# A change to a kernel

A Trainium2 kernel in raw Bass. Each change is traced through the code before it is run; then its result is given, and at the end why.

## The inputs

From the reference program:

~~~python
kernel_name = 'mk_vit_tower_d1_tok_img1024_r4_b50127'
~~~

The reference program's inputs, by name, type and shape:

~~~text
x: float32 [64, 3, 96, 96]
L0_tok_W: float32 [256, 768]
L0_tok_b: float32 [256]
L0_tok_class_token: float32 [1, 1, 256]
L0_tok_pos_embedding: float32 [1, 37, 256]
L0_attn_Wq: float32 [256, 256]
L0_attn_bq: float32 [256]
L0_attn_Wk: float32 [256, 256]
L0_attn_bk: float32 [256]
L0_attn_Wv: float32 [256, 256]
L0_attn_bv: float32 [256]
L0_attn_Wo: float32 [256, 256]
L0_attn_bo: float32 [256]
L0_attn_R: float32 [16, 16]
L0_ffn_rms_w: float32 [256]
L0_ffn_gate_w: float32 [8, 256]
L0_ffn_W1: float32 [8, 256, 1024]
L0_ffn_b1: float32 [8, 1024]
L0_ffn_W2: float32 [8, 1024, 256]
L0_ffn_b2: float32 [8, 256]
~~~

## The kernel

This version passes the check below. Parts that the changes do not touch are left out, as marked.

~~~python
from contextlib import ExitStack
import concourse.bass as bass
from concourse import mybir
F32 = mybir.dt.float32
F32R = mybir.dt.float32r
I32 = mybir.dt.int32
ALU = mybir.AluOpType
ACT = mybir.ActivationFunctionType
AX = mybir.AxisListType
P = 128
IMGS, N = 64, 37
T = IMGS * N
NT = -(-T // P)
D = 256
KD = D // P
PIX = 768
KP = PIX // P
HD = 16
GI = 8
NG = IMGS // GI
GC = GI * N
SL = 64
NE, FF = 8, 1024
KF = FF // P
KS = KF // 2
NS = (T + NE * (P - 1)) // P
LN_EPS, RMS_EPS, Z_EPS = 1e-5, 1e-6, 1e-8
KB = 1024
def pipeline(eng, n, skew, body, first=None, by=2, start=0):
    lo = first or (skew + 1 + by) // by * by
    hi = n // by * by
    for i in range(start, lo):
        body(i, i % by)
    with eng.Fori(lo // by, hi // by) as j:
        for u in range(by):
            body(by * j + u, u)
    for i in range(hi, n + skew):
        body(i, i % by)
def inside(i, n):
    return not isinstance(i, int) or 0 <= i < n
def after(eng, sem, count):
    if not isinstance(count, int) or count > 0:
        eng.wait_ge(sem, count)
def settle(eng, sem, count, settled, value):
    if not isinstance(count, int):
        eng.wait_ge(settled, value)
    eng.wait_ge(sem, count)
def vit_kernel(nc, xin, w_all, Rm, tok_b, cls_tok, pos, small_d, bo, W1, b1, W2, b2, consts, ids, out):
    with ExitStack() as ctx:
        def at(name, shape, dt, offset):
            return nc.alloc_sbuf_tensor_at(name, shape, dt, offset=offset)
        def sem(name):
            return ctx.enter_context(nc.semaphore(name))
        arena_bytes = 212832
        base = -(-nc.sbuf_base // 32) * 32
        ctx.enter_context(nc.sbuf_tensor("arena", [P, arena_bytes // 4], F32))
        class Region:
            def __init__(self, start, end):
                self.at, self.end = start, end
            def put(self, name, shape, dt):
                size = 4
                for s in shape[1:]:
                    size *= s
                size = -(-size // 32) * 32
                t = at(name, shape, dt, base + self.at)
                self.at += size
                assert self.at <= self.end, (name, self.at, self.end)
                return t
        EB = 4 * (KD * FF + KF * D)
        wff = at("wff", [P, NE, KD * FF + KF * D], F32, base)
        WEMB = KP * D
        WQKV = 3 * KD * D
        top0 = NE * EB
        low = Region(0, 2 * EB)
        wemb_hi = low.put("wemb_hi", [P, KP, D], F32R)
        wemb_lo = low.put("wemb_lo", [P, KP, D], F32R)
        x_raw = [low.put(f"x_raw{p}", [P, KP + 1, P], F32) for p in range(2)]
        x_hi = [low.put(f"x_hi{p}", [P, KP + 1, P], F32R) for p in range(2)]
        xhat = [low.put(f"xhat{p}", [P, D], F32) for p in range(2)]
        mid = Region(2 * EB, 5 * EB)
        xn_hi = mid.put("xn_hi", [P, KD, NT * P], F32R)
        xn_lo = mid.put("xn_lo", [P, KD, NT * P], F32R)
        vt1 = mid.put("vt1", [P, KD, GI, SL], F32)
        s_sb = mid.put("s_sb", [P, KD, GC], F32)
        late1 = Region(6 * EB, top0)
        w_raw = late1.put("w_raw", [P, WEMB + WQKV + KD * D], F32)
        x_lo = [late1.put(f"x_lo{p}", [P, KP, P], F32R) for p in range(2)]
        x_raw += [late1.put(f"x_raw{p}", [P, KP + 1, P], F32) for p in range(2, 4)]
        tab_raw = late1.put("tab_raw", [P, D], F32)
        tab_add = late1.put("tab_add", [P, D], F32)
        tab = late1.put("tab", [P, D], F32R)
        tab_tmp = late1.put("tab_tmp", [P, D], F32R)
        late2 = Region(6 * EB, top0)
        outT = late2.put("outT", [P, KD, NT * P], F32)
        kv_sb = late2.put("kv_sb", [P, 2, 2, 4 * P], F32)
        vt = [late2.put("vt0", [P, KD, GI, SL], F32), vt1]
        top = Region(top0, arena_bytes)
        cst = top.put("cst", [P, 5 * P + 2], F32)
        ident, mask = cst[:, 0:P], cst[:, P:2 * P]
        upper, ones = cst[:, 2 * P:3 * P], cst[:, 3 * P:4 * P]
        iota = cst[:, 4 * P:5 * P]
        valid = cst[:, 5 * P:5 * P + 1]
        id1 = top.put("id1", [P, NT], F32)
        small = top.put("small", [P, (3 + 1 + NE) * KD], F32)
        b_c = small[:, 0:3 * KD].rearrange("p (a k) -> p a k", k=KD)
        rms_c = small[:, 3 * KD:4 * KD]
        gate_sb = small[:, 4 * KD:].rearrange("p (k e) -> p k e", k=KD)
        b1_c = top.put("b1_c", [P, NE, KF], F32)
        eps_ln = top.put("eps_ln", [P, 1], F32)
        eps_n = top.put("eps_n", [P, 1], F32)
        eps_z = top.put("eps_z", [P, 1], F32)
        gate_rms = top.put("gate_rms", [P, KD, NE], F32)
        upper_r = top.put("upper_r", [P, P], F32R)
        unit = top.put("unit", [P, NE * NT], F32)
        mr = top.put("mr", [P, NT, 2], F32)
        std = top.put("std", [P, 2], F32)
        rstd = top.put("rstd", [P, 2], F32)
        mvt = [top.put(f"mvt{p}", [P, 2], F32) for p in range(2)]
        bn = [top.put(f"bn{p}", [P, 6], F32) for p in range(2)]
        gidx = top.put("gidx", [P, NS], I32)
        sidx = top.put("sidx", [P, NS], I32)
        slot_score = top.put("slot_score", [P, NS], F32)
        gi = [top.put(f"gi{p}", [P, 1], I32) for p in range(2)]
        si = [top.put(f"si{p}", [P, 1], I32) for p in range(2)]
        spare = top.put("spare", [P, 1], F32)
        e_tile = top.put("e_tile", [P, NS], I32)
        t19_0 = top.put("t19_0", [P, NT], F32)
        t19_1 = top.put("t19_1", [P, NT], F32)
        t19_2 = top.put("t19_2", [P, NT], F32)
        h_start = top.at
        h_tok = top.put("h_tok", [P, NT, D], F32)
        bias_start = top.at
        w1_s = [top.put(f"w1_s{p}", [P, KD, FF], F32) for p in range(2)]
        w2_hi = [top.put(f"w2_hi{p}", [P, KS, D], F32R) for p in range(2)]
        w2_lo = [top.put(f"w2_lo{p}", [P, KS, D], F32R) for p in range(2)]
        b2_bc = top.put("b2_bc", [P, NE, D], F32)
        work_start = top.at
        ph2 = Region(bias_start, work_start)
        wq_hi = ph2.put("wq_hi", [P, 3, KD, D], F32R)
        wq_lo = ph2.put("wq_lo", [P, 3, KD, D], F32R)
        blk = ph2.put("blk", [P, P], F32)
        r_hi = ph2.put("r_hi", [P, P], F32R)
        r_lo = ph2.put("r_lo", [P, P], F32R)
        q_hi = ph2.put("q_hi", [P, KD, GC], F32R)
        q_lo = ph2.put("q_lo", [P, KD, GC], F32R)
        k_hi = ph2.put("k_hi", [P, KD, GC], F32R)
        k_lo = ph2.put("k_lo", [P, KD, GC], F32R)
        kp = [ph2.put(f"kp{p}", [P, KD, GI, SL], F32) for p in range(2)]
        s_q = ph2.put("s_q", [P, KD, GC], F32)
        work = Region(work_start, arena_bytes)
        wo_hi = work.put("wo_hi", [P, KD, D], F32R)
        wo_lo = work.put("wo_lo", [P, KD, D], F32R)
        bo_split = work.put("bo_split", [P, D], F32R)
        ones_r = work.put("ones_r", [P, P], F32R)
        work2 = Region(work.at, arena_bytes)
        rbd_raw = ph2.put("rbd_raw", [P, P], F32)
        bo_raw = work2.put("bo_raw", [P, D], F32)
        bo_tmp = work2.put("bo_tmp", [P, D], F32R)
        kv_t = [work2.put(f"kv_t{r}", [P, 4 * P], F32) for r in range(2)]
        qp = [work2.put("qp0", [P, KD, GC], F32), mid.put("qp1", [P, KD, GC], F32)]
        s_k = ph2.put("s_k", [P, KD, GC], F32)
        work3 = Region(work.at, arena_bytes)
        oh = [(ph2 if p < 2 else work3).put(f"oh{p}", [P, KD, P], F32R) for p in range(4)]
        ol = [(ph2 if p < 2 else work3).put(f"ol{p}", [P, KD, P], F32R) for p in range(4)]
        late3 = Region(6 * EB + 4 * KD * NT * P, top0)
        g_tok = [late3.put(f"g_tok{p}", [P, D], F32) for p in range(2)]
        gT = [late3.put(f"gT{p}", [P, KD, P], F32) for p in range(2)]
        R = NE * NT
        rw = Region(work_start, arena_bytes)
        sp_hot = rw.put("sp_hot", [P, NT, P], F32R)
        rr = Region(h_start, bias_start)
        first_max = rw.put("first_max", [P, NE, NT], F32)
        onehot = rw.put("onehot", [P, NE, NT], F32R)
        rt1 = rw.put("rt1", [P, NE, NT], F32)
        rt2 = rw.put("rt2", [P, NE, NT], F32)
        tot = rw.put("tot", [P, NE, NT], F32)
        mx = rw.put("mx", [P, NT], F32)
        t19 = [t19_0, t19_1, t19_2] + [rw.put(f"t19_{i}", [P, NT], F32) for i in range(3, 6)]
        slot_i = rw.put("slot_i", [P, NT], I32)
        st_i = rw.put("st_i", [P, NT], I32)
        sp_i = rw.put("sp_i", [P, NT], I32)
        t8 = [rw.put(f"t8_{i}", [P, NE], F32) for i in range(6)]
        t8i = rw.put("t8i", [P, NE], I32)
        t26 = [rw.put(f"t26_{i}", [P, NS], F32) for i in range(3)]
        cmp26 = rw.put("cmp26", [P, NS, NE], F32)
        st_hot = rr.put("st_hot", [P, NT, NS], F32)
        sc_hi = rw.put("sc_hi", [P, NT], F32R)
        payload = rr.put("payload", [P, NT, 3, NS], F32R)
        ffn_a, ffn_b = Region(h_start, bias_start), Region(work_start, arena_bytes)
        act_f = [ffn_a.put(f"act_f{p}", [P, KF, P], F32) for p in range(2)]
        act_hi = [ffn_a.put(f"act_hi{p}", [P, KS, P], F32R) for p in range(2)]
        act_lo = [ffn_b.put(f"act_lo{p}", [P, KS, P], F32R) for p in range(2)]
        xT = [ffn_b.put(f"xT{p}", [P, KD, P], F32) for p in range(2)]
        row = [ffn_b.put(f"row{p}", [P, D + 2], F32) for p in range(2)]
        h2c = [ffn_b.put(f"h2c{p}", [P, D], F32) for p in range(2)]
        x_sb = ffn_b.put("x_sb", [P, D], F32)
        o_sb = ffn_b.put("o_sb", [P, D], F32)
        bank = [ctx.enter_context(nc.psum_tensor(f"bank{i}", [P, 2, 512], F32)) for i in range(4)]
        def bk(i):
            return bank[i // 2][:, i % 2, :]
        rows_d = nc.dram_tensor("rows_scratch", [NT * P, D + 2], F32).ap()
        out_rows = out.rearrange("b n d -> (b n) d")
        s = {}
        for name in (
            "w_in0 w_in1 w_rest_in tab_in cst_in zeroed w_emb_hi w_emb_lo w_hi w_split tab_sum tab_hi tab_done blk_done rbd_zero r_in "
            "x_in0 x_in1 x_in2 x_in3 x_hi_ready x_lo_ready emb_half emb_mm h_ready bn_done var_ready std_ready rstd_ready xhat_ready "
            "xhat_T xn_hi_ready xn_lo_ready tail_zero bo_hi bo_ready "
            "v_mm q_mm k_mm v_ready q_hi_ready q_lo_ready sq_ready k_hi_ready k_lo_ready sk_ready fq_mm fk_mm "
            "qp_ready kp_ready pair_T pair_ready kv_mm kv_ready z_ready s_mm o_mm s_copied out_ready "
            "oh_ready ol_ready wo_mm h2_bn h2_mv h2_std h2_rstd h2_kept mr_saved g_ready h2_saved gate_done gT_mm gT_ready logits_mm "
            "rt rt_act rt_pe st_hot_ready hot_ready hot_mm payload_ready payload_pool gather_table tables "
            "wff_in bias_in "
            "gi_ready si_ready row_in0 row_in1 x_ready row_copied x_T xT_ready w1_a w1_b w2_hi_ready w2_lo_ready s1_mm pre_act act_ready act_hi_ready act_lo_ready s2_mm b2_added o_ready "
            "o_saved"
        ).split():
            s[name] = sem(name)
        S = type("S", (), s)
        x_in = [S.x_in0, S.x_in1, S.x_in2, S.x_in3]
        row_in = [S.row_in0, S.row_in1]
        block = ctx.enter_context(nc.Block())
        PIECES = {NT - 3: 2, NT - 2: 0, NT - 1: 1, NT: 3}
        def piece(wq, wo, c):
            return wq[:, c, :, :].rearrange("p k d -> p (k d)") if c < 3 else wo[:].rearrange("p k d -> p (k d)")
        CST = 16 * 6
        WO_BANK = (0, 1, 5, 6)
        W2S = KD * FF + (KF - KS) * D
        HB = KP // 2
        @block.sync
        def _(sp):
            def load_x(i, p):
                after(sp, S.x_lo_ready, 2 * (i - 3))
                sp.dma_start(x_raw[p][:], xin[bass.ds(i, 1)].rearrange("a p k t -> (a p) k t")
                             if not isinstance(i, int) else xin[i]).then_inc(x_in[p], 16)
            wh = HB * D
            sp.dma_start(w_raw[:, 0:wh], w_all[:, 0:wh]).then_inc(S.w_in0, 16)
            load_x(0, 0)
            sp.dma_start(w_raw[:, wh:WEMB], w_all[:, wh:WEMB]).then_inc(S.w_in1, 16)
            for o in (0, 64):
                sp.dma_start(tab_raw[o:o + N, :], pos[0]).then_inc(S.tab_in, 16)
                sp.dma_start(tab_add[o:o + 1, :], cls_tok[0]).then_inc(S.tab_in, 16)
                sp.dma_start(tab_add[o + 1:o + N, :], tok_b[None, :].broadcast_to([N - 1, D])).then_inc(S.tab_in, 16)
            load_x(1, 1)
            load_x(2, 2)
            sp.dma_start(cst[:], consts).then_inc(S.cst_in, 16)
            load_x(3, 3)
            sp.dma_start(small[:], small_d).then_inc(S.cst_in, 16)
            sp.dma_start(id1[:], ids).then_inc(S.cst_in, 16)
            sp.dma_start(b1_c[:], b1).then_inc(S.cst_in, 16)
            for o in (0, 64):
                sp.dma_start(bo_raw[o:o + 1, :], bo[None, :]).then_inc(S.cst_in, 16)
            sp.dma_start(w_raw[:, WEMB:], w_all[:, WEMB:]).then_inc(S.w_rest_in, 16)
            sp.wait_ge(S.rbd_zero, 1)
            for h in range(P // HD):
                sp.dma_start(rbd_raw[h * HD:(h + 1) * HD, h * HD:(h + 1) * HD], Rm).then_inc(S.r_in, 16)
            with sp.Fori(1, NT // 4) as j:
                for p in range(4):
                    load_x(4 * j + p, p)
            for i in range(NT // 4 * 4, NT):
                load_x(i, i % 4)
            def load_expert(e, done):
                sp.dma_start(wff[:, e, 0:KD * FF].rearrange("p (k f) -> p k f", k=KD),
                             W1[e].rearrange("(k p) f -> p k f", p=P)).then_inc(done, 16)
                sp.dma_start(wff[:, e, KD * FF:].rearrange("p (k d) -> p k d", k=KF),
                             W2[e].rearrange("(k p) d -> p k d", p=P)).then_inc(done, 16)
            sp.wait_ge(S.xn_lo_ready, NT)
            load_expert(0, S.wff_in)
            load_expert(1, S.wff_in)
            load_expert(5, S.wff_in)
            sp.wait_ge(S.out_ready, NG)
            for e in range(2, 5):
                load_expert(e, S.wff_in)
            for c in range(5):
                i, n = 4 * c, min(4, NT - 4 * c)
                sp.wait_ge(S.h2_kept, i + n)
                sp.dma_start(rows_d[i * P:(i + n) * P, 0:D].rearrange("(i p) d -> p i d", p=P),
                             h_tok[:, i:i + n, :]).then_inc(S.h2_saved, 16)
            sp.wait_ge(S.g_ready, NT)
            sp.dma_start(rows_d[:, D:].rearrange("(i p) d -> p i d", p=P), mr[:]).then_inc(S.mr_saved, 16)
            sp.dma_start(b2_bc[:], b2[None].broadcast_to([P, NE, D])).then_inc(S.bias_in, 16)
            sp.wait_ge(S.logits_mm, NT)
            for e in range(6, NE):
                load_expert(e, S.wff_in)
        @block.gpsimd
        def _(pool):
            nc.gpsimd.memset(rbd_raw[:], 0.0).then_inc(S.rbd_zero, 1)
            for p in range(2):
                nc.gpsimd.memset(kp[p][:, :, :, N:], 0.0).then_inc(S.zeroed, 1)
            nc.gpsimd.memset(vt[1][:, :, :, N:], 0.0).then_inc(S.zeroed, 1)
            nc.gpsimd.memset(eps_ln[:], LN_EPS).then_inc(S.zeroed, 1)
            nc.gpsimd.memset(eps_n[:], RMS_EPS * LN_EPS)
            nc.gpsimd.memset(spare[:], 0.0)
            nc.gpsimd.memset(unit[:], 1.0)
            nc.gpsimd.memset(eps_z[:], Z_EPS).then_inc(S.zeroed, 1)
            def body(i, p):
                for h in range(2):
                    settle(pool, S.x_hi_ready, 2 * i + h + 1, S.cst_in, CST)
                    after(pool, S.emb_mm if h else S.emb_half, i - 1)
                    ks = slice(h * HB, h * HB + HB)
                    nc.gpsimd.tensor_tensor(x_lo[p % 2][:, ks, :], x_raw[p][:, ks, :], x_hi[p % 2][:, ks, :].bitcast(F32),
                                            ALU.subtract).then_inc(S.x_lo_ready, 1)
            pipeline(pool, NT, 0, body, by=4)
            pool.wait_ge(S.xn_lo_ready, NT)
            nc.gpsimd.memset(vt[0][:, :, :, N:], 0.0).then_inc(S.tail_zero, 1)
            nc.gpsimd.memset(outT[:, :, T:], 0.0).then_inc(S.tail_zero, 1)
            def low_out(i, p):
                settle(pool, S.oh_ready, i + 1, S.cst_in, CST)
                after(pool, S.wo_mm, i - 3)
                nc.gpsimd.tensor_tensor(ol[p][:], outT[:, :, bass.ds(i * P, P)], oh[p][:].bitcast(F32),
                                        ALU.subtract).then_inc(S.ol_ready, 1)
            pipeline(pool, NT, 0, low_out, by=4)
            pool.wait_ge(S.st_hot_ready, 1)
            for c, val in ((0, id1[:]), (2, t19_2[:])):
                nc.gpsimd.tensor_tensor(payload[:, :, c, :], st_hot[:], val[:, :, None].broadcast_to([P, NT, NS]),
                                        ALU.mult).then_inc(S.payload_pool, 1)
            pool.wait_ge(S.h2_saved, 16 * 5)
            pool.wait_ge(S.mr_saved, 16)
            def gather(t, p):
                pool.wait_ge(S.gather_table, 1)
                after(pool, S.x_ready, t - 1)
                after(pool, S.row_copied, t - 1)
                after(pool, row_in[p], 16 * (t // 2))
                nc.gpsimd.tensor_copy(gi[p][:], gidx[:, bass.ds(t, 1)]).then_inc(S.gi_ready, 1)
                pool.wait_ge(S.gi_ready, t + 1)
                nc.gpsimd.tensor_tensor(spare[:], spare[:], spare[:], ALU.add)
                nc.gpsimd.indirect_dma_start(
                    row[p][:], None, rows_d, bass.IndirectOffsetOnAxis(ap=gi[p][:, 0:1], axis=0)
                ).then_inc(row_in[p], 16)
            def scatter(t, p):
                if isinstance(t, int):
                    pool.wait_ge(S.tables, 1)
                settle(pool, S.o_ready, t + 1, S.tables, 1)
                after(pool, S.o_saved, 16 * t)
                nc.gpsimd.tensor_copy(si[p][:], sidx[:, bass.ds(t, 1)]).then_inc(S.si_ready, 1)
                pool.wait_ge(S.si_ready, t + 1)
                nc.gpsimd.tensor_tensor(spare[:], spare[:], spare[:], ALU.add)
                nc.gpsimd.indirect_dma_start(
                    out_rows, bass.IndirectOffsetOnAxis(ap=si[p][:, 0:1], axis=0), o_sb[:], None,
                    bounds_check=T - 1, oob_is_err=False).then_inc(S.o_saved, 16)
            def body4(t, p):
                if inside(t, NS):
                    gather(t, p)
                if inside(t - 2, NS):
                    settle(pool, S.act_hi_ready, t - 2 + 1, S.gather_table, 1)
                    after(pool, S.s2_mm, t - 2 - 1)
                    nc.gpsimd.tensor_tensor(act_lo[p][:], act_f[p][:, KF - KS:, :], act_hi[p][:].bitcast(F32),
                                            ALU.subtract).then_inc(S.act_lo_ready, 1)
                if inside(t - 3, NS):
                    scatter(t - 3, 1 - p)
            pipeline(pool, NS, 3, body4)
            pool.wait_ge(S.o_saved, 16 * NS)
        @block.scalar
        def _(act):
            def w_half(h):
                act.wait_ge(S.w_in1 if h else S.w_in0, 16)
                nc.scalar.copy(wemb_hi[:, h * HB:(h + 1) * HB, :].rearrange("p k d -> p (k d)"),
                               w_raw[:, h * HB * D:(h + 1) * HB * D]).then_inc(S.w_emb_hi, 1)
            w_half(0)
            def body(i, p):
                if inside(i, NT):
                    act.wait_ge(x_in[p], 16 * (i // 4 + 1))
                    for h in range(2):
                        after(act, S.emb_mm if h else S.emb_half, i - 1)
                        ks = slice(HB, KP + 1) if h else slice(0, HB)
                        nc.scalar.copy(x_hi[p % 2][:, ks, :], x_raw[p][:, ks, :]).then_inc(S.x_hi_ready, 1)
                    if isinstance(i, int) and i == 0:
                        w_half(1)
                    if isinstance(i, int) and i == 1:
                        act.wait_ge(S.zeroed, 5)
                j = i - 2
                if inside(j, NT):
                    act.wait_ge(S.var_ready, j + 1)
                    nc.scalar.activation(std[:, p % 2:p % 2 + 1], mvt[p % 2][:, 1:2], ACT.Sqrt,
                                         bias=eps_ln[:, 0:1]).then_inc(S.std_ready, 1)
                j = i - 3
                if inside(j, NT):
                    act.wait_ge(S.xhat_T, j + 1)
                    nc.scalar.copy(xn_hi[:, :, bass.ds(j * P, P)],
                                   bk(3 - p % 2)[:, 0:D].rearrange("p (k t) -> p k t", k=KD)).then_inc(S.xn_hi_ready, 1)
                if isinstance(i, int) and i in PIECES:
                    act.wait_ge(S.w_rest_in, 16)
                    c = PIECES[i]
                    nc.scalar.copy(piece(wq_hi, wo_hi, c), w_raw[:, WEMB + c * KD * D:WEMB + (c + 1) * KD * D]).then_inc(S.w_hi, 1)
                    if c == 3:
                        act.wait_ge(S.r_in, 16 * (P // HD))
                        nc.scalar.mul(r_hi[:], rbd_raw[:], 0.25).then_inc(S.w_hi, 1)
            pipeline(act, NT, 3, body, 4, 4)
            def proj(g, mm, pair, hi, hi_ready, sq, sq_ready, bias_row, free):
                act.wait_ge(mm, g + 1)
                after(act, free, g)
                for m in range(KD):
                    ins = nc.scalar.activation(hi[:, m, :], bank[pair][:, m, 0:GC], ACT.Identity,
                                               bias=b_c[:, bias_row, m:m + 1])
                ins.then_inc(hi_ready, 1)
                for m in range(KD):
                    ins = nc.scalar.activation(sq[:, m, :], bank[pair][:, m, 0:GC], ACT.Square,
                                               bias=b_c[:, bias_row, m:m + 1])
                ins.then_inc(sq_ready, 1)
            def pairs(g, js):
                for j in js:
                    act.wait_ge(S.pair_T, 4 * g + j + 1)
                    after(act, S.kv_mm, 4 * g + j - 1)
                    nc.scalar.copy(kv_t[j % 2][:], bk(6 + j % 2)).then_inc(S.pair_ready, 1)
            def residual(i, p):
                q = p % 2
# ... lines 405 to 452 left out
            act.wait_ge(S.rt, 3)
            nc.scalar.activation(rt2[:], rt1[:], ACT.Exp).then_inc(S.rt_act, 1)
            def body4(i, p):
                q = 1 - p
# ... lines 457 to 467 left out
                def silu(t):
                    if inside(t, NS):
                        act.wait_ge(S.pre_act, t + 1)
                        nc.scalar.activation(act_f[p][:], act_f[p][:], ACT.Silu).then_inc(S.act_ready, 1)
                        act.wait_ge(S.act_ready, t + 1)
                        after(act, S.s2_mm, t - 1)
                        nc.scalar.copy(act_hi[p][:], act_f[p][:, KF - KS:, :]).then_inc(S.act_hi_ready, 1)
                def rows(t):
                    if inside(t, NS):
                        act.wait_ge(S.x_T, t + 1)
                        after(act, S.s1_mm, t - 1)
                        for k in range(KD):
                            ins = nc.scalar.mul(xT[q][:, k, :], bk(6)[:, k * P:(k + 1) * P], rms_c[:, k:k + 1])
                        ins.then_inc(S.xT_ready, 1)
# ... lines 482 to 487 left out
        def _(dve):
            V = nc.vector
# ... lines 490 to 547 left out
            dve.wait_ge(S.bo_hi, 1)
            V.tensor_copy(bo_split[0:1, :], bo_raw[0:1, :])
            V.tensor_copy(bo_tmp[64:65, :], bo_raw[64:65, :]).then_inc(S.bo_hi, 1)
            dve.wait_ge(S.bo_hi, 2)
            V.tensor_tensor(bo_split[64:65, :], bo_raw[64:65, :], bo_tmp[64:65, :].bitcast(F32),
                            ALU.subtract).then_inc(S.bo_ready, 1)
            def low_part(g, pair, bias_row, hi, hi_ready, other, lo, lo_ready, free):
                dve.wait_ge(hi_ready, g + 1)
                dve.wait_ge(other, g + 1)
                after(dve, free, g)
                for m in range(KD):
                    ins = V.scalar_tensor_tensor(lo[:, m, :], bank[pair][:, m, 0:GC], b_c[:, bias_row, m:m + 1],
                                                 hi[:, m, :].bitcast(F32), ALU.add, ALU.subtract)
                ins.then_inc(lo_ready, 1)
            def mask_kv(g, p, half_i):
                dve.wait_ge(S.kv_mm, 4 * g + 2 * half_i + 2)
                after(dve, S.o_mm, g)
                for u in range(2):
                    ins = V.tensor_tensor(kv_sb[:, half_i, u, :].rearrange("p (a c) -> p a c", a=4),
                                          bk(4 + u).rearrange("p (a c) -> p a c", a=4),
                                          mask[:, None, :].broadcast_to([P, 4, P]), ALU.mult)
                ins.then_inc(S.kv_ready, 1)
# ... lines 570 to 616 left out
            def it(x):
                return x[:, None, :].broadcast_to([P, NE, NT])
            def ex(x):
                return x[:, :, None].broadcast_to([P, NE, NT])
# ... lines 621 to 623 left out
            def r(name, ins):
                done[name] = len(done) + 1
                ins.then_inc(S.rt, 1)
            def need(name):
                dve.wait_ge(S.rt, done[name])
# ... lines 629 to 632 left out
            need("max")
            r("is_max", V.tensor_tensor(first_max[:], logit_ei, it(mx), ALU.is_equal))
            r("below", V.tensor_tensor(rt1[:], logit_ei, it(mx), ALU.subtract))
            prio = iota[:, NE:0:-1]
            need("is_max")
            r("prio", V.tensor_tensor(first_max[:], first_max[:], ex(prio), ALU.mult))
            need("prio")
            r("first", V.tensor_reduce(t19[0][:], first_max[:].rearrange(tiles_last), AX.X, ALU.max))
            need("first")
            r("onehot", V.tensor_tensor(onehot[:], it(t19[0]), ex(prio), ALU.is_equal))
            need("onehot")
            r("valid", V.tensor_scalar(onehot[:, :, NT - 1], onehot[:, :, NT - 1].bitcast(F32), valid, None, ALU.mult))
            dve.wait_ge(S.rt_act, 1)
            r("sum", V.tensor_reduce(t19[1][:], rt2[:].rearrange(tiles_last), AX.X, ALU.add))
            dve.wait_ge(S.rt_pe, 1)
            r("tot", V.tensor_copy(tot[:].rearrange("p e i -> p (e i)"), bk(6)[:, 0:R]))
            need("sum")
            r("score", V.reciprocal(t19[1][:], t19[1][:]))
            need("tot")
            r("scan", V.tensor_tensor_scan(rt1[:].rearrange(flat), unit[:], tot[:].rearrange(flat), 0.0,
                                           ALU.mult, ALU.add))
            need("score")
            r("score_valid", V.tensor_scalar(t19[1][:, NT - 1:NT], t19[1][:, NT - 1:NT], valid, None, ALU.mult))
            need("scan")
            r("before", V.tensor_tensor(tot[:], rt1[:], tot[:], ALU.subtract))
            need("score_valid")
            r("score_hi", V.tensor_copy(sc_hi[:], t19[1][:]))
            need("before")
            r("tokens", V.tensor_tensor(t8[0][:], rt1[:, :, NT - 1], tot[:, :, 0], ALU.subtract))
            need("tokens")
            r("rank", V.tensor_tensor(rt1[:].rearrange(flat), bk(5)[:, 0:R], tot[:].rearrange(flat), ALU.add))
            r("round", V.tensor_scalar(t8i[:], t8[0][:], float(P - 1), None, ALU.add))
            r("score_lo", V.tensor_tensor(t19_2[:], t19[1][:], sc_hi[:].bitcast(F32), ALU.subtract))
            need("round")
            r("shift", V.tensor_scalar(t8i[:], t8i[:], 7, None, ALU.arith_shift_right))
            need("shift")
            r("tiles", V.tensor_copy(t8[1][:], t8i[:]))
            need("tiles")
            r("ends", V.tensor_tensor_scan(t8[2][:], unit[:, 0:NE], t8[1][:], 0.0, ALU.mult, ALU.add))
            need("ends")
            r("starts", V.tensor_tensor(t8[3][:], t8[2][:], t8[1][:], ALU.subtract))
            need("starts")
            r("offset", V.scalar_tensor_tensor(t8[4][:], t8[3][:], float(P), tot[:, :, 0], ALU.mult, ALU.subtract))
            need("offset")
            r("slots", V.tensor_tensor(rt1[:], rt1[:], ex(t8[4]), ALU.add))
            need("slots")
            r("own", V.tensor_tensor(rt1[:], rt1[:], onehot[:].bitcast(F32), ALU.mult))
            need("own")
            r("slot", V.tensor_reduce(t19[3][:], rt1[:].rearrange(tiles_last), AX.X, ALU.add))
            need("slot")
            r("slot_i", V.tensor_copy(slot_i[:], t19[3][:]))
# ... lines 684 to 695 left out
            for a, b in ((0, NT // 2), (NT // 2, NT)):
                V.tensor_tensor(sp_hot[:, a:b, :], iota[:, None, :].broadcast_to([P, b - a, P]),
                                t19[5][:, a:b, None].broadcast_to([P, b - a, P]), ALU.is_equal).then_inc(S.hot_ready, 1)
                if a == 0:
                    dve.wait_ge(S.st_hot_ready, 1)
                    V.tensor_tensor(payload[:, :, 1, :], st_hot[:], sc_hi[:].bitcast(F32)[:, :, None].broadcast_to([P, NT, NS]),
                                    ALU.mult).then_inc(S.payload_ready, 1)
            r("passed", V.tensor_tensor(cmp26[:], iota[:, 0:NS, None].broadcast_to([P, NS, NE]),
                                        t8[2][:, None, :].broadcast_to([P, NS, NE]), ALU.is_ge))
            need("passed")
            r("e", V.tensor_reduce(t26[0][:], cmp26[:], AX.X, ALU.add))
            need("e")
            r("e_tile", V.tensor_scalar(e_tile[:], t26[0][:], float(NE - 1), None, ALU.min))
            dve.wait_ge(S.hot_mm, NT)
            V.tensor_scalar(gidx[:], bk(7)[:, 0:NS], -1.0, 0.0, ALU.add, ALU.max).then_inc(S.gather_table, 1)
            r("empty", V.tensor_scalar(t26[1][:], bk(7)[:, 0:NS], 0.0, 4096.0, ALU.is_equal, ALU.mult))
            r("score_part", V.tensor_copy(t26[2][:], bk(7)[:, NS:2 * NS]))
            need("empty")
            r("sidx", V.scalar_tensor_tensor(sidx[:], bk(7)[:, 0:NS], -1.0, t26[1][:], ALU.add, ALU.add))
            need("score_part")
            V.tensor_tensor(slot_score[:], bk(7)[:, 2 * NS:3 * NS], t26[2][:], ALU.add).then_inc(S.tables, 1)
            def body4(i, p):
                q = 1 - p
# ... lines 719 to 724 left out
                if inside(t, NS):
# ... lines 726 to 728 left out
                    V.tensor_tensor(act_f[p][:], bank[p][:].rearrange("p a (b t) -> p (a b) t", t=P),
                                    b1_c[:, bass.ds(e, 1), :].rearrange("p a k -> p (a k)")[:, :, None].broadcast_to([P, KF, P]),
                                    ALU.add).then_inc(S.pre_act, 1)
                    dve.wait_ge(S.w2_hi_ready, t + 1)
# ... lines 733 to 739 left out
                if inside(t, NS):
                    dve.wait_ge(S.s2_mm, t + 1)
                    dve.wait_ge(S.b2_added, t + 1)
                    after(dve, S.o_saved, 16 * t)
                    V.scalar_tensor_tensor(o_sb[:], bk(7)[:, 0:D], slot_score[:, bass.ds(t, 1)], h2c[q][:],
                                           ALU.mult, ALU.add).then_inc(S.o_ready, 1)
                t = i - 1
# ... lines 747 to 750 left out
                if inside(i, NS):
                    dve.wait_ge(row_in[p], 16 * (i // 2 + 1))
                    after(dve, S.x_T, i)
                    V.tensor_scalar(x_sb[:], row[p][:, 0:D], row[p][:, D:D + 1], row[p][:, D + 1:D + 2],
                                    ALU.subtract, ALU.mult).then_inc(S.x_ready, 1)
            dve.wait_ge(S.tables, 1)
# ... lines 757 to 760 left out
        def _(pe):
            def mm(o, lhsT, rhs, first, last):
                return nc.tensor.matmul(o, lhsT, rhs, start=first, stop=last, skip_group_check=True)
            def mm3(o, w, x, first, last):
                mm(o, w[1], x[0], first, False)
                mm(o, w[0], x[1], False, False)
                return mm(o, w[0], x[0], False, last)
            def project(g, which, pair):
                for m in range(KD):
                    for k in range(KD):
                        ins = mm3(bank[pair][:, m, 0:GC],
                                  (wq_hi[:, which, k, m * P:(m + 1) * P], wq_lo[:, which, k, m * P:(m + 1) * P]),
                                  (xn_hi[:, k, bass.ds(g * GC, GC)], xn_lo[:, k, bass.ds(g * GC, GC)]),
                                  k == 0, k == KD - 1)
                return ins
# ... lines 776 to 809 left out
            def feature(pair, hi, lo, sq, between=None):
                for m in range(KD):
                    o = bank[pair][:, m, 0:GC]
                    for n, (w, x) in enumerate(((r_lo, hi), (r_hi, lo), (r_hi, hi), (blk, sq))):
                        ins = mm(o, w[:], x[:, m, :], n == 0, n == 3)
                        if between:
                            between(4 * m + n)
                return ins
            def output(h, ph, n):
                b, m = n // KD, n % KD
                if n == 0:
                    pe.wait_ge(S.kv_ready, 2 * h + 1)
                    pe.wait_ge(S.pair_ready, 4 * h + 4)
                if n == GI:
                    pe.wait_ge(S.kv_ready, 2 * h + 2)
                c = (b // 2 % 2) * 2 * P + m * P
                return mm(bk(6 + m)[:, b * N:(b + 1) * N], kv_sb[:, b // 4, b % 2, c:c + P],
                          qp[ph][:, m, b * N:(b + 1) * N], True, True)
            def pair_T(g, p, j):
                pe.wait_ge(S.kp_ready, g + 1)
                pe.wait_ge(S.v_ready, g + 1)
                after(pe, S.pair_ready, 4 * g + j - 1)
                if j < 2:
                    after(pe, S.out_ready, g)
                o = bk(6 + j % 2)
                for c, buf in enumerate((vt[p], kp[p])):
                    for m in range(KD):
                        ins = nc.tensor.transpose(o[:, (2 * c + m) * P:(2 * c + m + 1) * P], buf[:, m, 2 * j:2 * j + 2, :].rearrange("p b t -> p (b t)"),
                                                  ident)
                ins.then_inc(S.pair_T, 1)
            def pair_kv(g, j):
                pe.wait_ge(S.pair_ready, 4 * g + j + 1)
                if j == 2:
                    pe.wait_ge(S.kv_ready, 2 * g + 1)
                for u in range(2):
                    for m in range(KD):
                        ins = mm(bk(4 + u)[:, ((j % 2) * 2 + m) * P:((j % 2) * 2 + m + 1) * P],
                                 kv_t[j % 2][64 * u:64 * u + N, (2 + m) * P:(3 + m) * P],
                                 kv_t[j % 2][64 * u:64 * u + N, m * P:(m + 1) * P], True, True)
                ins.then_inc(S.kv_mm, 1)
            def residual(i, p):
# ... lines 851 to 874 left out
            def attend(i, p):
# ... lines 876 to 899 left out
                if inside(h, NG):
                    if inside(g, NG):
                        pe.wait_ge(S.v_ready, g + 1)
                    else:
                        pe.wait_ge(S.s_copied, h + 1)
                    pair_kv(h, 0)
# ... lines 906 to 911 left out
                if inside(h, NG):
                    pair_kv(h, 2)
                    pair_kv(h, 3)
                first_half = (lambda n: output(h, ph, n)) if inside(h, NG) else None
                if inside(g, NG):
                    pe.wait_ge(S.k_lo_ready, g + 1)
                    feature(1, k_hi, k_lo, s_k, first_half).then_inc(S.fk_mm, 1)
                else:
                    residual(1, 1)
                    for n in range(GI):
# ... lines 922 to 937 left out
            for i in range(NT):
                if i in (0, NT // 2):
                    pe.wait_ge(S.hot_ready, 1 if i == 0 else 2)
                mm(bk(7)[:, 0:3 * NS], sp_hot[:, i, :], payload[:, i, :, :].rearrange("p c s -> p (c s)"),
                   i == 0, i == NT - 1).then_inc(S.hot_mm, 1)
            def x_T(t, p):
                pe.wait_ge(S.x_ready, t + 1)
                after(pe, S.xT_ready, t)
                for k in range(KD):
                    ins = nc.tensor.transpose(bk(6)[:, k * P:(k + 1) * P], x_sb[:, k * P:(k + 1) * P], ident)
                ins.then_inc(S.x_T, 1)
            def body4(i, p):
# ... lines 950 to 953 left out
                if inside(t, NS):
# ... lines 955 to 957 left out
                    after(pe, S.pre_act, t - 1)
                    for f in range(KF):
                        for k in range(KD):
                            ins = mm(bank[p][:, f // 4, f % 4 * P:(f % 4 + 1) * P], w1_s[p][:, k, f * P:(f + 1) * P],
# ... lines 962 to 966 left out
                if inside(t, NS):
                    e = pe.value_load(e_tile[0:1, bass.ds(t, 1)], min_val=0, max_val=NE - 1)
                    after(pe, S.o_ready, t)
                    pe.wait_ge(S.act_ready, t + 1)
                    for k in range(KF - KS):
                        c = KD * FF + k * D
                        mm(bk(7)[:, 0:D], act_f[q][:, k, :], wff[:, bass.ds(e, 1), c:c + D].rearrange("p a n -> p (a n)"),
                           k == 0, False)
                    pe.wait_ge(S.w2_lo_ready, t + 1)
                    pe.wait_ge(S.act_lo_ready, t + 1)
                    for k in range(KS):
                        ins = mm3(bk(7)[:, 0:D], (act_hi[q][:, k, :], act_lo[q][:, k, :]),
                                  (w2_hi[q][:, k, :], w2_lo[q][:, k, :]), False, k == KS - 1)
                    ins.then_inc(S.s2_mm, 1)
            pe.wait_ge(S.tables, 1)
            pipeline(pe, NS, 3, body4)
def kernel(**inputs):
# ... lines 984 to 987 left out
    def blocks(w):
        k, m = w.shape
        return np.ascontiguousarray(w.reshape(k // P, P, m).transpose(1, 0, 2).reshape(P, -1))
# ... lines 991 to 1005 left out
    consts = np.concatenate([
        np.eye(P, dtype=f), (head[:, None] == head[None, :]).astype(f),
        (np.arange(P)[:, None] < np.arange(P)[None, :]).astype(f), np.ones((P, P), f),
        np.tile(np.arange(P, dtype=f), (P, 1)),
        np.tile((np.arange(P) < T - (NT - 1) * P).astype(f)[:, None], (1, 2))], axis=1)
# ... lines 1011 to 1015 left out
    arrays = {
        "xin": xin, "w_all": w_all, "Rm": inputs["L0_attn_R"], "tok_b": inputs["L0_tok_b"],
        "cls_tok": inputs["L0_tok_class_token"], "pos": inputs["L0_tok_pos_embedding"],
        "small": small, "bo": inputs["L0_attn_bo"],
        "W1": inputs["L0_ffn_W1"], "b1": np.asarray(inputs["L0_ffn_b1"]).reshape(NE, KF, P).transpose(2, 0, 1), "W2": inputs["L0_ffn_W2"], "b2": inputs["L0_ffn_b2"],
        "consts": consts, "ids": ids,
    }
    arrays = {k: np.ascontiguousarray(v) for k, v in arrays.items()}
    nc = bacc.Bacc("TRN2", target_bir_lowering=False, num_devices=1)
    args = [nc.dram_tensor(k, v.shape, mybir.dt.from_np(v.dtype), kind="ExternalInput").ap() for k, v in arrays.items()]
    out = nc.dram_tensor("out", (IMGS, N, D), F32, kind="ExternalOutput").ap()
# ... lines 1027 to 1030 left out
~~~

## The check

Each version is built for the chip and then run in the instruction-level simulator with its race detector on. The run must end, and the outputs must be finite and agree with the reference within bounds. A version can fail by a data race, a semaphore race, a deadlock, NaN or inf, wrong values, a read of memory that it has not written, or a refusal by the build. The simulator fills memory that was never written with NaN and refuses most reads of bytes that still belong to an earlier tile.

## Change 1, to the kernel above

~~~diff
--- before.py
+++ after.py
@@ -22,7 +22,7 @@
 SL = 64
 NE, FF = 8, 1024
 KF = FF // P
-KS = KF // 2
+KS = 5
 NS = (T + NE * (P - 1)) // P
 LN_EPS, RMS_EPS, Z_EPS = 1e-5, 1e-6, 1e-8
 KB = 1024
@@ -154,9 +154,9 @@
         ones_r = work.put("ones_r", [P, P], F32R)
         work2 = Region(work.at, arena_bytes)
         rbd_raw = ph2.put("rbd_raw", [P, P], F32)
-        bo_raw = work2.put("bo_raw", [P, D], F32)
-        bo_tmp = work2.put("bo_tmp", [P, D], F32R)
-        kv_t = [work2.put(f"kv_t{r}", [P, 4 * P], F32) for r in range(2)]
+        bo_raw = ph2.put("bo_raw", [P, D], F32)
+        bo_tmp = ph2.put("bo_tmp", [P, D], F32R)
+        kv_t = [(work2 if r else ph2).put(f"kv_t{r}", [P, 4 * P], F32) for r in range(2)]
         qp = [work2.put("qp0", [P, KD, GC], F32), mid.put("qp1", [P, KD, GC], F32)]
         s_k = ph2.put("s_k", [P, KD, GC], F32)
         work3 = Region(work.at, arena_bytes)
@@ -169,20 +169,20 @@
         rw = Region(work_start, arena_bytes)
         sp_hot = rw.put("sp_hot", [P, NT, P], F32R)
         rr = Region(h_start, bias_start)
-        first_max = rw.put("first_max", [P, NE, NT], F32)
+        first_max = rr.put("first_max", [P, NE, NT], F32)
         onehot = rw.put("onehot", [P, NE, NT], F32R)
-        rt1 = rw.put("rt1", [P, NE, NT], F32)
-        rt2 = rw.put("rt2", [P, NE, NT], F32)
-        tot = rw.put("tot", [P, NE, NT], F32)
+        rt1 = rr.put("rt1", [P, NE, NT], F32)
+        rt2 = rr.put("rt2", [P, NE, NT], F32)
+        tot = rr.put("tot", [P, NE, NT], F32)
         mx = rw.put("mx", [P, NT], F32)
         t19 = [t19_0, t19_1, t19_2] + [rw.put(f"t19_{i}", [P, NT], F32) for i in range(3, 6)]
         slot_i = rw.put("slot_i", [P, NT], I32)
         st_i = rw.put("st_i", [P, NT], I32)
         sp_i = rw.put("sp_i", [P, NT], I32)
-        t8 = [rw.put(f"t8_{i}", [P, NE], F32) for i in range(6)]
-        t8i = rw.put("t8i", [P, NE], I32)
-        t26 = [rw.put(f"t26_{i}", [P, NS], F32) for i in range(3)]
-        cmp26 = rw.put("cmp26", [P, NS, NE], F32)
+        t8 = [rr.put(f"t8_{i}", [P, NE], F32) for i in range(6)]
+        t8i = rr.put("t8i", [P, NE], I32)
+        t26 = [rr.put(f"t26_{i}", [P, NS], F32) for i in range(3)]
+        cmp26 = rr.put("cmp26", [P, NS, NE], F32)
         st_hot = rr.put("st_hot", [P, NT, NS], F32)
         sc_hi = rw.put("sc_hi", [P, NT], F32R)
         payload = rr.put("payload", [P, NT, 3, NS], F32R)
@@ -193,8 +193,8 @@
         xT = [ffn_b.put(f"xT{p}", [P, KD, P], F32) for p in range(2)]
         row = [ffn_b.put(f"row{p}", [P, D + 2], F32) for p in range(2)]
         h2c = [ffn_b.put(f"h2c{p}", [P, D], F32) for p in range(2)]
-        x_sb = ffn_b.put("x_sb", [P, D], F32)
-        o_sb = ffn_b.put("o_sb", [P, D], F32)
+        x_sb = ffn_a.put("x_sb", [P, D], F32)
+        o_sb = ffn_a.put("o_sb", [P, D], F32)
         bank = [ctx.enter_context(nc.psum_tensor(f"bank{i}", [P, 2, 512], F32)) for i in range(4)]
         def bk(i):
             return bank[i // 2][:, i % 2, :]
~~~

### Trace

1. The hunks in order.
   - `KS` goes from 4 to 5. It resizes `w2_hi`, `w2_lo`, `act_hi`, `act_lo`, the slice `KF - KS` and `W2S`.
   - `bo_raw`, `bo_tmp` and `kv_t0` move from work2 to ph2. `kv_t1` stays, and `qp0` shifts with it.
   - `first_max`, `rt1`, `rt2`, `tot`, `t8`, `t8i`, `t26` and `cmp26` move from rw to rr, ahead of `st_hot` and `payload`.
   - `x_sb` and `o_sb` move from ffn_b to ffn_a.
   - No semaphore line changes.

2. Constants: T=2368, NT=19, NS=26, GC=296, EB=16384, top0=131072. The arena leaves 212832-131072 = 81760 bytes for `top`.
   - The puts from `cst` through `t19_2` add up to 5632, so h_start is at 5632.
   - `h_tok` takes 19456, so bias_start is 25088.
   - `w1_s` takes 16384, `w2_hi` and `w2_lo` take 10240 each, and `b2_bc` takes 8192.
   - work_start is therefore 70144, which leaves 11616 bytes above it and 45056 for ph2.

3. Does ph2 fit?
   - wq 12288; `blk`, `r_hi`, `r_lo` 1536 (13824); q/k splits 9472 (23296); `kp` 8192 (31488); `s_q` 2368 (33856); `rbd_raw` 512 (34368).
   - `bo_raw` and `bo_tmp` 2048 (36416); `kv_t0` 2048 (38464); `s_k` 2368 (40832); oh/ol for p<2 4096 (44928).
   - 44928 is below 45056, with 128 bytes spare.

4. The regions at work_start have a limit of 11616.
   - work takes 5632. work2 adds 2048+2368, for 10048. work3 adds 4096, for 9728.
   - rw: `sp_hot` 9728, `onehot` 608, `mx` 96, three `t19` 288, three index tiles 288, `sc_hi` 96, for 11104.
   - ffn_b: `act_lo` 5120, `xT` 2048, `row` 2112, `h2c` 2048, for 11328.
   - All three fit.

5. The regions in h_tok's span have a limit of 19456.
   - rr: four tiles of 608 (2432), `t8` 192, `t8i` 32, `t26` 384, `cmp26` 832 (3872), `st_hot` 1984 (5856), `payload` 5952 (11808).
   - ffn_a: `act_f` 8192, `act_hi` 5120, `x_sb` and `o_sb` 2048, for 15360.
   - Space gives no refusal.

6. Do the FFN loops follow KS=5? PE runs `for k in range(KF - KS)` for k=0..2 on `act_f` with the raw W2. It then runs `for k in range(KS)` for k=0..4 on the split operands. ScalarE copies `act_f[p][:, KF - KS:, :]`, chunks 3..7, into five slots, and gpsimd subtracts the same slice. `W2S = KD * FF + (KF - KS) * D` starts at chunk 3. The start flag stays at the first plain matmul and the stop flag at k == 4. One more chunk goes through three split products, which is the form already used for four. The W2 split writers are not printed.

7. `bo_raw` in ph2: sync loads it with no wait. The bytes at ph2 offset 34368 have no earlier printed user, and the later alias is `w2_lo` (26624..36864). DVE reads it before the attention work. The later writers come in the FFN. This placement holds.

8. `kv_t0` at 36416..38464 overlaps `b2_bc`, whose DMA follows `g_ready` 19. Its last reader, `pair_kv(7, 2)`, comes before the last output projections on PE. The Trainium skill's TensorE page says matmuls complete in program order, so those reads end before the results behind `g_ready` exist.

9. work3 now aliases other tiles: `oh2` and `oh3` lie on `kv_t1` (0..2048), and `ol2` and `ol3` lie on `qp0` (2048..4416). Before, `ol2` and `ol3` lay on `kv_t0`. Can residual tile 2 be written while PE still reads `kv_t1` in `pair_kv(7, 3)`, or `qp0` in group 6? Tiles 0 and 1 keep ph2 buffers, apart from work3, and PE calls `residual(1, 1)` inside the last attend. The code that gates `oh` for i=2 is not printed. Gpsimd writes `ol` only behind `oh_ready`, so it inherits that gate. Group 6's `qp0` reads come before group 7's `pair_kv(7, 2)`, whose buffer `ol2` already had to respect. Only `kv_t1` against `oh2` remains open, and no printed line shows a fault.

10. The router scratch now lies on `h_tok` tiles 0..3. Sync reads those bytes in the first save, `rows_d[i * P:(i + n) * P, 0:D]`, counted by `h2_saved`. `first_max` is written by `is_max` after `need("max")`, which depends on all logits. All engine reads of `h_tok` feeding the logits precede that. The DMA read has to be ordered on its own, as by a wait on `h2_saved`. Gpsimd's `pool.wait_ge(S.h2_saved, 16 * 5)` comes after its `payload` products and does not help DVE. The old `st_hot` at h_start also needed such a wait on DVE, and it is not printed either. It can stand in 621-623 or 629-632, which would cover `first_max`, or in 684-695, which would be too late. The printed lines do not decide this. ScalarE's `rt2` write waits for `S.rt` 3, so it inherits DVE's order.

11. Inside rr, `st_hot` (3872) and `payload` (5856) are disjoint from `rt1`, `tot`, `t8`, `t26` and `cmp26`. The `passed` and `e` steps, which use `cmp26` and `t26` while PE reads `payload`, therefore touch separate bytes.

12. `act_f[0]` covers rr 0..4096, `t26[2]` among it. Its first write by DVE needs `s1_mm` of tile 0, and PE enters after `pe.wait_ge(S.tables, 1)`. `tables` is incremented by the instruction that reads `t26[2]`. `act_hi` (8192..13312) covers the end of `payload`, whose last reads end at `hot_mm` 19, before `gather_table`.

13. `x_sb` and `o_sb` at 13312..15360 alias only `h_tok` tiles 13 and 14. `x_sb` waits for `row_in`, which follows gpsimd's `h2_saved` 80, the full count of five DMAs. The Trainium skill's DMA page says only the full increment shows that a transfer has finished, and 80 is all of it. `o_sb` comes later still, behind `s2_mm`.

14. `h2c` (9280..11328) now covers `onehot`, `t19[3..5]`, the index tiles and `sc_hi`. `row` lies inside `sp_hot`. `row` is gathered after `gather_table`, which DVE increments after `hot_mm` 19. By then `sp_hot` has been read, and `sc_hi`, `t19[5]` and `onehot` were consumed. `h2c` is built from `row`, so it follows.

15. Weighing: capacity, loop bounds and FFN aliases all close on printed lines. The riskiest new access is the early `first_max` write over `h_tok` tile 0 against the first `h2_saved` DMA; a DVE wait on that semaphore must exist, but its place is unseen. Second is `oh2` over `kv_t1`. The router sequence closes its overlaps with `act_f` through `pe.wait_ge(S.tables, 1)`. No printed line shows a certain fault, so a pass is the forecast, with a data race as the main alternative.

Verdict before the run: it passes the check (chance of passing: 58 in 100).

### Result

The version failed with a data race.

~~~text
RaceCondition: Single-core race (core 0)
WRITE(first_max_148) without proper synchronization with prior op READ(h_tok_103) that updates h2_saved to 16, but this WRITE only waited on h2_saved >= 0. The prior op is SDMA packets on HWDGE queue of SP (qSPDynamicHW) engines 0,1,2,3,4,5,6,7,8,9,10,11,12,13,14,15 (#54 on engine 0).
Prior Instruction I-293 :  SP DMACopy wait:S[h2_kept]>=4 out=[dt.float32@rows_scratch_set:[[258, 128], [33024, 4], [1, 256]]] in=[dt.float32@h_tok_103_set:[[4864, 128], [256, 4], [1, 256]]] queue=qSPDynamicHW mode=Copy oob_is_err=True cce_op=AluOpType.bypass single_packet=False ant_dge_precooked=True  update:S[h2_saved]+=16
Current Instruction I-2231 : DVE TensorTensor wait:S[rt]>=1 out=[dt.float32@first_max_148_set:[[152, 128], [1, 152]]] in=[dt.float32@bank2_set:[[1024, 128], [1, 8], [8, 19]], dt.float32@mx_153_set:[[19, 128], [0, 8], [1, 19]]] op=AluOpType.is_equal  update:S[rt]++1
~~~

## Trying a fix

Step 10 found it: the `is_max` write I-2231 to `first_max` waits only for `rt` 1, with `h2_saved` at 0, against DMA I-293. Since five saves share that semaphore, DVE needs the full 80 before its first write into `rr`.

~~~diff
--- before.py
+++ after.py
@@ -632,4 +632,5 @@
             r("max", V.tensor_reduce(mx[:], logit.rearrange("p (i e) -> p i e", e=NE), AX.X, ALU.max))
             need("max")
+            dve.wait_ge(S.h2_saved, 16 * 5)
             r("is_max", V.tensor_tensor(first_max[:], logit_ei, it(mx), ALU.is_equal))
             r("below", V.tensor_tensor(rt1[:], logit_ei, it(mx), ALU.subtract))
~~~

DVE now writes `first_max`, `rt1` and the later router tiles only after all five saves have landed; ScalarE's `rt2` inherits this through `rt` 3. The saves wait only for `h2_kept`, which should be complete before the logits, so no deadlock is expected. No space total moves. The left-out W2 splitters and later FFN aliases remain the risk, since the failure stopped the run before they were fully exercised. Chance of passing: 83 in 100.

The patched version passed the check.

The run confirms the cure: the message is gone and no fault shows behind it; the patched version was not run on a chip. The whole change stays. Given up is any overlap of the later saves with the router's steps from `is_max`; a semaphore of its own for the first save, waited for before `is_max`, would also do if the waits for `16 * 5` were split between the two semaphores, since the moved tiles end at 3872, inside its 4096 bytes. "with `h2_saved` at 0" is no semaphore value: `>= 0` means no wait. That `h2_kept` completes before the logits rests on left-out lines.

## Why change 1 failed

The engine reads of `h_tok` that lead to the logits do not cover the save, which is a separate reader. The Trainium skill's DMA page gives the rule: only the full count tells that a DMA has finished, and increments of DMAs in flight on one semaphore can fill a smaller count. Before the change `first_max` lay in `rw`, off `h_tok`, so `is_max` needed no such wait.

A chip would be exposed too. A late descriptor could read router values, and `rows_scratch` would carry them into the gather. The save waits only for `h2_kept` 4 and `is_max` comes after the logits, so the save may often finish first, but nothing guarantees it; not run.

The trace in hindsight. Step 10 reached the right pair, quoted the save and noted that `pool.wait_ge(S.h2_saved, 16 * 5)` does not help DVE. It then allowed that an unseen DVE wait might stand before `is_max`, and step 15 forecast a pass on that.

The printed code gave a reason to expect the wait later. In the first kernel the router tiles on `h_tok` were `st_hot` and `payload`, so a DVE wait on `h2_saved` was needed only before `st_hot`, whose write likely stands after `slot_i`, in lines 684 to 695. The change added no wait, so the early write could not be presumed covered.

To carry over. When scratch moves onto a buffer that a DMA still reads, look for a wait for the full count of that DMA's completion semaphore, on the writing engine or handed on to it through another semaphore, before the first new write. A wait placed for the region's former first user, later in the program, does not cover an earlier one.
